# A change to a kernel

A Trainium2 kernel in raw Bass for eight cores. Each change is traced through the code before it is run; then its result is given, and at the end why.

## The kernel

This version passes the check below. Parts that the changes do not touch are left out, as marked.

~~~python
from contextlib import ExitStack
import numpy as np
import concourse.bass as bass
from concourse import mybir
F32 = mybir.dt.float32
F32R = mybir.dt.float32r
BF16 = mybir.dt.bfloat16
F16 = mybir.dt.float16
U32 = mybir.dt.uint32
ALU = mybir.AluOpType
ACT = mybir.ActivationFunctionType
AX_X = mybir.AxisListType.X
AX_XY = mybir.AxisListType.XY
P = 128
HEADS = 32
EPS = 1e-5
CLIP = 1e-5
QMAX = 127.0
ROUND = 1.5 * 2.0 ** 23
# ... lines 20 to 26 stand in the diff
HIGH_BITS = 0xFFFFF000
EXPONENT = 0x7F800000
def at_least(eng, sem, value):
    if value > 0:
        eng.wait_ge(sem, value)
class Steps:
    def __init__(self, eng, sem, base):
        self.eng, self.sem, self.count = eng, sem, base
    def then(self, ins):
        self.count += 1
        ins.then_inc(self.sem, 1)
        self.eng.wait_ge(self.sem, self.count)
def some(steps, n):
    for _ in range(n):
        if next(steps, 0) == 0:
            return
def build(nc, x, ctxT, pos, g_xattn, g_ffn, Wq, Wkv, Wout, bout, w1T_in, b1, ln_g, ln_b, w2T_in, b2, out):
    NT, S, D = x.shape
    KC = ctxT.shape[2]
    F = ln_g.shape[0]
    HD = D // HEADS
    assert S == P and HD == 16 and D == 512
    KD, KF = D // P, F // P
# ... lines 50 to 53 left out
    PAIRS = HEADS // 2
    NOC = 4
# ... lines 56 to 58 left out
    SOFTMAX_SCALE = float(1.0 / np.sqrt(np.float32(HD)))
    with ExitStack() as keep:
        def sb(name, shape, dt=F32):
            return keep.enter_context(nc.sbuf_tensor(name, shape, dt))
        def sem(name):
            return keep.enter_context(nc.semaphore(name))
        identf, identb, identh = sb("identf", [P, P]), sb("identb", [P, P], BF16), sb("identh", [P, P], F16)
        ones = sb("ones", [P, P])
        sel = sb("sel", [P, HEADS], BF16)
        neg_half, minus_round = sb("neg_half", [P, 1]), sb("minus_round", [P, 1])
        is_lo, not_lo = sb("is_lo", [P, 1]), sb("not_lo", [P, 1])
        w1T, w2T = sb("w1T", [P, KD, F], BF16), sb("w2T", [P, KF, D], BF16)
        Wq_sb, Wkv_sb, Wo_sb = sb("Wq_sb", [P, KD, D]), sb("Wkv_sb", [P, KC, 2 * D]), sb("Wo_sb", [P, KD, D])
        b1s = sb("b1s", [P, 512], F32R)
        bout_row, b2_row = sb("bout_row", [P, D]), sb("b2_row", [P, D])
        gates, tgate = sb("gates", [P, 2]), sb("tgate", [P, 2])
        wsum, sw, inv_sw = sb("wsum", [P, 2 * NW]), sb("sw", [P, 2]), sb("inv_sw", [P, 2])
        dq2_row = sb("dq2_row", [P, 1])
        posT = sb("posT", [P, NT, AXES])
# ... lines 78 to 86 stand in the diff
        neg_mu1, rs1 = sb("neg_mu1", [P, NT]), sb("rs1", [P, NT])
        xn_mem = sb("xn_mem", [P, 2, D])
        xn = [xn_mem[:, n, :] for n in range(2)]
        xT, aT, cT = sb("xT", [P, KD, P]), sb("aT", [P, KD, P]), sb("cT", [P, NT, KC, P])
        QT, KT = ([sb(f"{name}{n}", [P, PAIRS, P], F16) for n in range(2)] for name in ("QT", "KT"))
        v_sb = [sb(f"v_sb{n}", [P, HEADS, 2 * HD]) for n in range(2)]
        neg_max, nm, mT = sb("neg_max", [P, HEADS]), sb("nm", [P, 2, 2, HEADS], BF16), sb("mT", [P, P], BF16)
# ... lines 94 to 100 stand in the diff
        f2 = {n: sb(f"f2_{n}", [P, NT]) for n in ("sum", "neg_mu", "var", "rstd", "ms", "rms", "clip", "scale",
                                                  "mul", "dq")}
        amax2, ssq2 = sb("amax2", [P, NT, 2]), sb("ssq2", [P, NT, 2])
        x1n = sb("x1n", [P, D])
        b1f, b1h = sb("b1f", [P, D]), x1n
# ... lines 106 to 109 left out
        pv_mem = sb("pv_mem", [P, 4, D])
        zqT_mem = sb("zqT_mem", [P, NT * KC * P])
        stage = [sb(f"stage{n}", [P, CW]) for n in range(2 * NW - 1)]
        rope_c = [rope_mem[:, n, :] for n in range(2)]
        rope_s = [rope_mem[:, 2 + n, :] for n in range(2)]
        roped = rope_c
        halves = [halves_mem[:, 2 * n:2 * n + 2, :].rearrange("p c n -> p (c n)").bitcast(F16)
                  .rearrange("p (h s d) -> p h s d", h=HEADS, s=4) for n in range(2)]
        HI, LO = (slice(0, 3, 2), slice(0, 2)), (1, 2)
# ... lines 119 to 128 left out
        banks = keep.enter_context(nc.psum_tensor("bank", [P, 8, 512], F32))
        bank = [banks[:, n, :] for n in range(8)]
        bS, bO, bR = bank[0:2], bank[2:4], bank[4:8]
        shifted_octet, score_octet = banks[:, 0:2, :], banks[:, 5:7, :]
# ... lines 133 to 151 stand in the diff
        s_ln1, s_rs1, s_xn, s_xb = sem("s_ln1"), sem("s_rs1"), sem("s_xn"), sem("s_xb")
        s_xTp, s_xT = sem("s_xTp"), sem("s_xT")
        s_q, s_k, s_v = sem("s_q"), sem("s_k"), sem("s_v")
        s_rope, s_roped, s_qhi, s_qlo = sem("s_rope"), sem("s_roped"), sem("s_qhi"), sem("s_qlo")
        s_stk, s_stc, s_vs = sem("s_stk"), [sem("s_stc_act"), sem("s_stc_dve")], sem("s_vs")
        s_S, s_max, s_nm, s_mTp, s_mT = (sem(n) for n in ("s_S", "s_max", "s_nm", "s_mTp", "s_mT"))
        s_ST, s_exp, s_PV, s_oT, s_oq = (sem(n) for n in ("s_ST", "s_exp", "s_PV", "s_oT", "s_oq"))
        s_rden, s_norm, s_aTp, s_aT = (sem(n) for n in ("s_rden", "s_norm", "s_aTp", "s_aT"))
        s_o, s_x1 = sem("s_o"), sem("s_x1")
        s_ln2, s_rs2, s_x1n, s_amax1, s_q1, s_inv, s_hi3 = (sem(n) for n in ("s_ln2", "s_rs2", "s_x1n", "s_amax1",
                                                                            "s_q1", "s_inv", "s_hi3"))
        s_xq, s_xqTp, s_xqT, s_r3T, s_xb2 = (sem(n) for n in ("s_xq", "s_xqTp", "s_xqT", "s_r3T", "s_xb2"))
        s_h, s_silu, s_gelu, s_mu3, s_var3, s_rs3 = (sem(n) for n in ("s_h", "s_silu", "s_gelu", "s_mu3", "s_var3",
                                                                     "s_rs3"))
        s_z1, s_z, s_amax3, s_ssq, s_rms3, s_qz, s_dq2 = (sem(n) for n in ("s_z1", "s_z", "s_amax3", "s_ssq", "s_rms3",
                                                                          "s_qz", "s_dq2"))
        s_inv_sw = sem("s_inv_sw")
        s_zq, s_zqTp, s_zqT, s_y, s_out = ([sem("s_zq_pool"), sem("s_zq_dve")], sem("s_zqTp"), [sem("s_zqT_act"), sem("s_zqT_dve")],
                                           sem("s_y"), sem("s_out"))
        STK = 4
        BY_ACT = (0, 1, 3, 4, 5, 7)
# ... lines 173 to 178 stand in the diff
            m = (q - NW) * (KF // NW)
            return w2T[:, m:m + KF // NW, :].rearrange("p c n -> p (c n)")
        def integers(t, first, n):
            return t[:, first:first + n].bitcast(F16)[:, 0:2 * n:2]
        def lane(t, n):
            return t[:, n:n + 1]
        with nc.Block() as block:
# ... lines 186 to 194 stand in the diff
                    sp.dma_start(rows[:, t, :], x[t, :, :]).then_inc(s_x[t], 16)
                sp.dma_start(raw[0], w1T_in[:, 0, :]).then_inc(s_load[0], 16)
                sp.dma_start(gates[:, 0:1], g_xattn.partition_broadcast(P)).then_inc(s_gates, 16)
                sp.dma_start(gates[:, 1:2], g_ffn.partition_broadcast(P)).then_inc(s_gates, 16)
                for q in range(1, NW):
                    sp.dma_start(raw[q], w1T_in[:, q, :]).then_inc(s_load[q], 16)
                sp.dma_start(bout_row[:, :], bout.partition_broadcast(P)).then_inc(s_bout, 16)
                sp.dma_start(b2_row[:, :], b2.partition_broadcast(P)).then_inc(s_bout, 16)
                sp.wait_ge(s_b1z, 1)
# ... lines 204 to 206 left out
                sp.dma_start(Wo_sb[:, :, :], Wout).then_inc(s_mat[2], 16)
                for q in range(NW, 2 * NW):
                    sp.dma_start(raw[q], w2T_in[:, q - NW, :]).then_inc(s_load[q], 16)
# ... lines 210 to 217 left out
            def _(pe):
                def product(dst, lhsT, W, cols, signal):
                    chunks = len(lhsT)
                    for c in range(chunks):
                        ins = pe.matmul(dst, lhsT[c], W[:, c, cols], start=(c == 0), stop=(c == chunks - 1))
                        if c == chunks - 1:
                            ins.then_inc(signal, 1)
                        yield
                def rows_transposed(t):
                    pe.wait_ge(s_xn, t + 1)
                    at_least(pe, s_xT, t)
                    if t == 2:
                        pe.wait_ge(s_mT, 1)
                    if t == 3:
                        pe.wait_ge(s_scale, 1)
                    for j in range(KD):
                        ins = pe.transpose(bR[0][:, P * j:P * j + P], xn[t % 2][:, P * j:P * j + P], identf[:, :])
# ... lines 235 to 240 stand in the diff
                    if t == 3:
                        pe.wait_ge(s_rope, 5)
                    yield from product(q_bank[t][:, :], [xT[:, c, :] for c in range(KD)], Wq_sb, slice(0, D), s_q)
                def keys(t):
                    pe.wait_ge(s_mat[1], 16)
                    pe.wait_ge(s_ctx, 16)
                    if t > 1:
                        pe.wait_ge(s_max, NOC * t)
                    yield from product(k_bank[t][:, :], [cT[:, t, c, :] for c in range(KC)], Wkv_sb, slice(0, D), s_k)
                def values(t):
# ... lines 251 to 290 stand in the diff
                    pe.wait_ge(s_nm, 2 * t + 2)
                    pe.wait_ge(s_xT, min(t + 2, NT))
                    if t == 1:
# ... lines 294 to 296 left out
                    pe.transpose(bR[0][:, :].bitcast(BF16)[:, 0:P],
                                 nm[:, :, :, :].rearrange("p a b h -> p (a b h)"), identb[:, :]).then_inc(s_mTp, 1)
                def shifted(t, j):
# ... lines 300 to 306 stand in the diff
                            head = slice(64 * i, 64 * i + 64)
                            pe.matmul(bS[i][:, P * p:P * p + P], KT[t % 2][head, 4 * j + p, :],
                                      QT[t % 2][head, 4 * j + p, :], start=True, stop=False)
                        for i in range(2):
                            head, n = slice(64 * i, 64 * i + 64), 8 * j + 4 * i + p
                            ins = pe.matmul(bS[i][:, P * p:P * p + P], sel[head, n:n + 1].broadcast_to([64, P]),
                                            mT[head, :], start=False, stop=True)
                    ins.then_inc(s_ST, 1)
                def weighted_values(t, j):
                    pe.wait_ge(s_exp, t * NOC + j + 1)
                    if j == 0:
                        pe.wait_ge(s_vs, t + 1)
                        at_least(pe, s_norm, t)
                        if t == 0:
                            pe.wait_ge(s_rope, 3)
# ... lines 322 to 326 left out
                    for i in range(2):
                        k = 2 * j + i
                        for p in range(4):
                            ins = pe.matmul(bO[k // 4][32 * p:32 * p + 32, P * (k % 4):P * (k % 4) + P],
# ... lines 331 to 333 left out
                def tokens_back(t, half):
                    pe.wait_ge(s_oT, 2 * t + half + 1)
                    for j in range(4):
                        ins = pe.transpose(bO[half][:, P * j:P * j + P], oT[half][:, P * j:P * j + P], identf[:, :])
                    ins.then_inc(s_oq, 1)
                def attention_transposed(t):
                    pe.wait_ge(s_norm, t + 1)
                    for j in range(KD):
                        ins = pe.transpose(bO[1][:, P * j:P * j + P], attn[:, P * j:P * j + P], identf[:, :])
# ... lines 343 to 353 left out
                def quantised_row(t):
# ... lines 355 to 361 left out
                    src = integers(x1n, 0, D)
# ... lines 363 to 367 left out
                def hidden(t):
                    for n in range(NF):
# ... lines 370 to 386 left out
                        for kc in range(KD):
                            ins = pe.matmul(dst[:, :], xqT[:, t, kc, :], w1T[:, kc, 512 * n:512 * n + 512],
# ... lines 389 to 391 left out
                def hidden_rows(t, half):
# ... lines 393 to 395 left out
                    for j in range(8):
                        m = 8 * half + j
                        ins = pe.transpose(bO[half][:, :].bitcast(F16)[:, P * j:P * j + P],
                                           integers(z[t], P * m, P), identh[:, :])
                    ins.then_inc(s_zqTp, 1)
                def ffn_out(t, half):
# ... lines 402 to 406 left out
                    for m in range(8 * half, 8 * half + 8):
                        ins = pe.matmul(bS[t % 2][:, :], zqT[:, m, :], w2T[:, m, :], start=(m == 0),
                                        stop=(m == KF - 1))
                    if half == 1:
                        ins.then_inc(s_y, 1)
                def awake(times, where):
                    for _ in range(times):
                        pe.matmul(where[:, 0:P], identf[:, :], identf[:, :], start=True, stop=True)
# ... lines 415 to 440 stand in the diff
                    values_next = values(r)
                    outp = out_projection(b - 1) if b else iter(())
                    queries_next = queries(n)
# ... lines 444 to 476 left out
                    keys_next = keys(n)
# ... lines 478 to 543 left out
                for t in range(NT):
# ... lines 545 to 547 left out
                    else:
                        awake(6, bS[1])
                    hidden_rows(t, 0)
                    hidden_rows(t, 1)
                    if t > 1:
                        awake(3, bR[0])
                    ffn_out(t, 0)
# ... lines 555 to 562 stand in the diff
                    act.activation(abs_junk[BY_ACT.index(q) % 2], raw[q], ACT.Abs,
                                   accum_out=wsum[:, q:q + 1]).then_inc(s_wsum[1], 1)
                def ternary(q):
# ... lines 566 to 572 left out
                def rows_out(t):
                    act.wait_ge(s_xTp, t + 1)
                    at_least(act, s_q, t)
                    act.activation(xT[:, :, :].rearrange("p c n -> p (c n)"), bR[0][:, :],
# ... lines 577 to 583 stand in the diff
                                   .broadcast_to([P, HEADS, 2, HD]), ACT.Copy).then_inc(s_qhi, 1)
                def values(t):
                    act.wait_ge(s_v, t + 1)
                    act.wait_ge(s_one, 2)
                    at_least(act, s_PV, NOC * (t - 1))
                    act.activation(v_sb[t % 2][:, :, 0:HD], v_bank[t][:, :].rearrange("p (h d) -> p h d", d=HD),
                                   ACT.Copy).then_inc(s_vs, 1)
                def stack_out(t, n):
# ... lines 592 to 598 stand in the diff
                    act.activation(probs[j % 2], shifted_octet, ACT.Exp,
                                   scale=e_scale[:, t:t + 1]).then_inc(s_exp, 1)
                def values_out(t, half):
                    act.wait_ge(s_PV, t * NOC + 2 * half + 2)
                    at_least(act, s_oq, 2 * (t - 1) + half + 1)
                    act.activation(oT[half], bO[half][:, :], ACT.Copy).then_inc(s_oT, 1)
                def attention_out(t):
                    act.wait_ge(s_aTp, t + 1)
                    at_least(act, s_o, t)
                    act.activation(aT[:, :, :].rearrange("p c n -> p (c n)"), bO[1][:, :],
                                   ACT.Copy).then_inc(s_aT, 1)
# ... lines 610 to 615 left out
                def gelu(t):
                    act.wait_ge(s_silu, NF * (t + 1))
                    act.activation(hid[t], hid[t], ACT.Gelu,
                                   accum_out=lane(f2["sum"], t)).then_inc(s_gelu, 1)
# ... lines 620 to 627 left out
                def variance(t):
                    act.wait_ge(s_mu3, t + 1)
                    junk_free()
                    act.activation(junk, hid[t], ACT.Square, bias=lane(f2["neg_mu"], t),
                                   accum_out=lane(f2["var"], t)).then_inc(s_var3, 1)
                    junk_uses["variance"] += 1
                def squares(t):
                    for half in range(2):
# ... lines 636 to 638 left out
                        act.activation(junk[:, HF * half:HF * half + HF], z[t][:, HF * half:HF * half + HF],
                                       ACT.Square, accum_out=ssq2[:, t, half:half + 1]).then_inc(s_ssq, 1)
                    junk_uses["squares"] += 2
                def integers_out(t):
                    act.wait_ge(s_zqTp, 2 * t + 1)
                    at_least(act, s_y, t)
                    act.activation(zqT[:, 0:8, :].rearrange("p c n -> p (c n)"), bO[0][:, :].bitcast(F16), ACT.Copy,
                                   bias=-F16_BASE).then_inc(s_zqT[0], 1)
                def silu_row(t):
                    for n in range(NF):
# ... lines 649 to 666 stand in the diff
                chunk_sum(1)
                chunk_sum(3)
                for b in range(NT - 2):
# ... lines 670 to 749 left out
            def _(pool):
# ... lines 751 to 753 left out
                def rounded(q):
# ... lines 755 to 759 left out
                    pool.tensor_scalar(whole_numbers[q], raw[q], lane(sw, q // NW), ROUND, ALU.mult,
                                       ALU.add).then_inc(s_round, 1)
# ... lines 762 to 765 left out
                def plus_bout(t):
                    pool.wait_ge(s_xn, t + 1)
                    pool.wait_ge(s_gbias, 1)
                    pool.tensor_tensor(rows[:, t, :], rows[:, t, :], bout_row[:, :], ALU.add).then_inc(s_xb, 1)
                def rotated(t, n):
                    pool.wait_ge(s_rope, 2 * t + n + 1)
# ... lines 772 to 778 stand in the diff
                def ffn_norms(t):
                    step = Steps(pool, s_rs2, RS2_STEPS * t)
                    pool.wait_ge(s_ln2, 2 * t + 2)
                    var, rstd, ms = mv2[:, t, 1:2], lane(f1["rstd"], t), lane(f1["ms"], t)
                    step.then(pool.tensor_scalar(lane(f1["neg_mu"], t), mv2[:, t, 0:1], -1.0, 1.0, ALU.mult, ALU.mult))
# ... lines 784 to 816 left out
                for n in range(2):
                    pool.memset(v_sb[n][:, :, HD:2 * HD], 1.0).then_inc(s_one, 1)
                pool.wait_ge(s_consts, 5)
# ... lines 820 to 825 left out
                deviations(0, 1)
                normalised(0)
                for n in range(2):
# ... lines 829 to 838 stand in the diff
                rotated(1, 1)
                low_half(1, 0)
                low_half(1, 1)
# ... lines 842 to 885 left out
            def _(dve):
                def chunk_sum(q):
                    dve.wait_ge(s_load[q], 16)
                    dve.tensor_reduce(wsum[:, q:q + 1], raw[q], AX_X, ALU.add,
                                      apply_absolute_value=True).then_inc(s_wsum[0], 1)
                def scale(n):
                    dve.wait_ge(s_tot, n + 1)
                    dve.tensor_reduce(lane(inv_sw, n), bR[0][:, 0:NW], AX_X, ALU.add).then_inc(s_inv_sw, 1)
# ... lines 894 to 897 left out
                    dve.reciprocal(lane(sw, n), lane(inv_sw, n)).then_inc(s_scale, 1)
                def rotate(t, n):
                    src, cs, sn, ready = ((q_bank[t], cs_q, sn_q, s_q), (k_bank[t], cs_k, sn_k, s_k))[n]
# ... lines 901 to 907 stand in the diff
                    dve.tensor_tensor(view(rope_s[n]), view(src[:, :])[:, :, :, ::-1],
                                      sn[:, t, :, :].unsqueeze(1).broadcast_to([P, HEADS, NANG, 2]),
                                      ALU.mult).then_inc(s_rope, 1)
                def stack_out(t, n):
# ... lines 912 to 922 stand in the diff
                    dve.wait_ge(s_max, NOC * (t + 1))
                    dve.tensor_copy(nm[:, :, 0, :], twice).then_inc(s_nm, 1)
                    dve.wait_ge(s_nm, 2 * t + 1)
                    dve.tensor_tensor(nm[:, :, 1, :], twice, nm[:, :, 0, :], ALU.subtract).then_inc(s_nm, 1)
                def maxima_out(t):
                    dve.wait_ge(s_mTp, t + 1)
                    at_least(dve, s_ST, NOC * t)
                    dve.tensor_copy(mT[:, :], bR[0][:, :].bitcast(BF16)[:, 0:P]).then_inc(s_mT, 1)
                def normalise(t):
# ... lines 932 to 936 left out
                    for half in range(2):
                        dve.wait_ge(s_rden, 2 * t + half + 1)
                        for o in range(2):
                            src = bO[half][:, :].rearrange("p (j o q e) -> p j o q e", j=2, o=2, q=4)[:, :, o, :, 0:HD]
# ... lines 941 to 944 left out
                            ins = dve.tensor_tensor(dst, src, den.unsqueeze(3).broadcast_to([P, 2, 4, HD]), ALU.mult)
# ... lines 946 to 956 left out
                def row_factors(t):
# ... lines 958 to 977 left out
                    dve.tensor_tensor(parts[:, :, 1], inv_dq.broadcast_to([P, NF]), parts[:, :, 0],
                                      ALU.subtract).then_inc(s_inv, 1)
                def row_integers_out(t):
                    dve.wait_ge(s_xqTp, t + 1)
                    dve.tensor_scalar(xqT[:, t, :, :].rearrange("p c n -> p (c n)"),
                                      bQ[t][:, :].bitcast(F16)[:, 0:KD * P], F16_BASE, None,
                                      ALU.subtract).then_inc(s_xqT, 1)
                    dve.tensor_copy(r3T[:, t, :], bQ[t][:, 256:256 + P]).then_inc(s_r3T, 1)
                def centred(t):
# ... lines 987 to 993 stand in the diff
                        dve.wait_ge(s_PV, NOC * NT)
                    if t == 3:
                        dve.wait_ge(s_tern, 2 * NW)
                    zt = z[t]
                    dve.scalar_tensor_tensor(zt[:, :], hid[t], lane(f2["neg_mu"], t), g_row[:, :], ALU.add,
# ... lines 999 to 1009 left out
                def normed_maxima(t):
                    zt = z[t]
                    for half in range(2):
                        dve.wait_ge(s_z, 2 * t + half + 1)
                        dve.tensor_reduce(amax2[:, t, half:half + 1], zt[:, HF * half:HF * half + HF], AX_X, ALU.max,
                                          apply_absolute_value=True).then_inc(s_amax3, 1)
# ... lines 1016 to 1032 left out
                def result(t):
# ... lines 1034 to 1036 left out
                    dve.scalar_tensor_tensor(rows[:, t, :], bS[t % 2][:, :], lane(f2["dq"], t), rows[:, t, :],
                                             ALU.mult, ALU.add).then_inc(s_out, 1)
                dve.memset(ones[:, :], 1.0).then_inc(s_consts, 1)
                dve.memset(neg_half[:, :], -0.5).then_inc(s_consts, 1)
                dve.memset(minus_round[:, :], -ROUND).then_inc(s_consts, 1)
# ... lines 1042 to 1044 left out
                dve.tensor_copy(identb[:, :], identf[:, :]).then_inc(s_consts, 1)
                dve.tensor_copy(identh[:, :], identf[:, :]).then_inc(s_consts, 1)
                dve.wait_ge(s_consts, 5)
                def statistics(t):
                    dve.wait_ge(s_x[t], 16)
# ... lines 1050 to 1067 stand in the diff
                        trig.then(dve.tensor_scalar(turn[:, :, :], ang[:, :, :], turns, ROUND, ALU.mult, ALU.add))
                    else:
                        trig.then(dve.tensor_scalar(turn[:, :, :], ang[:, :, :], shift, turns, ALU.add, ALU.mult))
                        trig.then(dve.tensor_scalar(turn[:, :, :], turn[:, :, :], ROUND, None, ALU.add))
                    trig.then(dve.tensor_scalar(turn[:, :, :], turn[:, :, :], ROUND, None, ALU.subtract))
                    trig.then(dve.scalar_tensor_tensor(dst[:, :, :], turn[:, :, :], -TWO_PI_HI, ang[:, :, :],
                                                       ALU.mult, ALU.add))
                    trig.then(dve.scalar_tensor_tensor(dst[:, :, :], turn[:, :, :], -TWO_PI_LO, dst[:, :, :],
                                                       ALU.mult, ALU.add))
                    if shift != 0.0:
                        trig.then(dve.tensor_scalar(dst[:, :, :], dst[:, :, :], shift, None, ALU.add))
# ... lines 1079 to 1108 stand in the diff
                dve.tensor_tensor(sn_k[:, :, :, :].rearrange("p t f e -> p t (f e)"),
                                  sinT[:, :, :, :].rearrange("p t f e -> p t (f e)"),
                                  c_rec[:, :].unsqueeze(2).broadcast_to([P, NT, 2 * NANG]),
                                  ALU.mult).then_inc(s_cs, 1)
# ... lines 1113 to 1122 stand in the diff
                for j in range(NOC):
                    maximum(0, j)
                maxima_cut(0)
# ... lines 1126 to 1211 left out
def kernel(x, ctx_1024, fside_BxSx2_0, g_xattn, g_ffn, L0_xattn_Wq, L0_xattn_Wkv, L0_xattn_Wout, L0_xattn_bout,
# ... lines 1213 to 1215 left out
    B, S, D = x.shape
    NT = B // CORES
    DC, F = ctx_1024.shape[2], L0_ffn_w1.shape[0]
# ... lines 1219 to 1231 left out
    for core in range(CORES):
# ... lines 1233 to 1246 left out
~~~

## The check

Each version is built for the chip and then run in the instruction-level simulator with its race detector on. The run must end, and the outputs must be finite and agree with the reference within bounds. A version can fail by a data race, a semaphore race, a deadlock, NaN or inf, wrong values, a read of memory that it has not written, or a refusal by the build. The simulator fills memory that was never written with NaN and refuses most reads of bytes that still belong to an earlier tile. The race detector takes semaphore waits and drains, with what follows from them, as order. Queue order serves between TensorE's matmuls and transposes, except in the row-tile case below; on another engine it does not order a compute instruction's write after an earlier compute instruction's read, whatever the distance. It also counts as data races, when nothing orders them, two engines on one PSUM bank and 32-partition quadrant, reads included; two matmuls from different row tiles of one tiling mode into one bank and quadrant; and two Pool instructions in which different Q7 cores both read or both write the same 16 partitions, the cores being counted from each operand's start partition. A wait on an engine's compute instruction covers its earlier compute instructions. Most reads of SBUF or PSUM bytes last written under another tensor's name are refused, padding included.

## Change 1, to the kernel above

~~~diff
--- before.py
+++ after.py
@@ -20,7 +20,7 @@
 F16_BASE = 1536.0
 ROUND_F16 = ROUND + 0x6600
 TINY = 1e-18
-RANGE = 16.0
+RANGE_Q, RANGE_K = 2048.0, 32768.0
 ROPE_BASE = 10000.0
 TWO_PI_HI = 6.28125
 TWO_PI_LO = 2.0 * np.pi - 6.28125
@@ -78,9 +78,8 @@
         cosT, sinT = sb("cosT", [P, NT, NANG]), sb("sinT", [P, NT, NANG, 2])
         cs_q, sn_q = sb("cs_q", [P, NT, NANG]), sb("sn_q", [P, NT, NANG, 2])
         cs_k, sn_k = sb("cs_k", [P, NT, NANG]), sb("sn_k", [P, NT, NANG, 2])
-        big, big_pow = (sb(n, [P, 2 + NT]) for n in ("big", "big_pow"))
-        big_rec, q_unscale = sb("big_rec", [P, 2 + NT]), sb("q_unscale", [P, 1])
-        big_top = sb("big_top", [P, 1])
+        top, ssq, norm_pow = sb("top", [P, NT + 1]), sb("ssq", [P, NT + 3]), sb("norm_pow", [P, 2 + NT])
+        norm_rec, q_unscale = sb("norm_rec", [P, 2 + NT]), sb("q_unscale", [P, 1])
         c_pow, c_rec, e_scale = sb("c_pow", [P, NT]), sb("c_rec", [P, NT]), sb("e_scale", [P, NT])
         rows = sb("rows", [P, NT, D])
         st1, mv1 = sb("st1", [P, NT, 6]), sb("mv1", [P, NT, 2])
@@ -94,7 +93,7 @@
         rden, attn = sb("rden", [P, HEADS]), sb("attn", [P, D])
         ang, turn, red, redc = (attn[:, NT * NANG * n:NT * NANG * (n + 1)].rearrange("p (t a) -> p t a", t=NT)
                                 for n in range(4))
-        table_probe = sb("table_probe", [P, 1])
+        table_probe = sb("table_probe", [P, 2])
         st2, mv2 = sb("st2", [P, NT, 6]), sb("mv2", [P, NT, 2])
         f1 = {n: sb(f"f1_{n}", [P, NT]) for n in ("neg_mu", "rstd", "amax", "ms", "rms", "clip", "scale", "mul",
                                                   "dq", "inv_dq")}
@@ -133,19 +132,24 @@
         q_bank, k_bank, v_bank = [bR[1], bO[0], bR[3], bR[3]], [bR[2], bO[1], bR[1], bR[1]], [bR[3], bR[2], bR[2], bR[2]]
         bQ, bH = [bR[3], bR[0], bS[0], bS[1]], [bR[2], bR[3], bR[0], bR[1]]
         o_bank = [bO[1], bO[1], bR[1], bO[1]]
-        NB = 2 + NT
-        big_rows, big_all = bS[0], bS[1]
+        stk_bank = [[bS[0], bS[1], bR[1], bR[2]]] + [[bR[1], bR[2], bR[1], bR[2]]] * (NT - 1)
+        first_octets = [score_octet, shifted_octet, score_octet, shifted_octet]
+        NN = 2 + NT
+        norm_all = bS[1]
+        square_junk = [pv_mem[:, n, :].bitcast(BF16) for n in range(2)]
         s_pos, s_ctx, s_gates, s_bout, s_b1 = (sem(n) for n in ("s_pos", "s_ctx", "s_gates", "s_bout", "s_b1"))
         s_rows = [sem("s_row_g"), sem("s_row_b")]
         s_x = [sem(f"s_xload{t}") for t in range(NT)]
         s_mat = [sem(f"s_mat_{n}") for n in ("q", "k", "o", "v")]
+        s_wq2 = sem("s_wq2")
         s_load = [sem(f"s_load{q}") for q in range(2 * NW)]
         s_store = sem("s_store")
         s_ident, s_consts, s_sel, s_trigstep, s_red, s_trig = (sem(n) for n in ("s_ident", "s_consts", "s_sel",
                                                                                "s_trigstep", "s_red", "s_trig"))
         s_b1z, s_b1step, s_b1f, s_b1s = sem("s_b1z"), sem("s_b1step"), sem("s_b1f"), sem("s_b1s")
-        s_big, s_bigT, s_bigtop, s_bigall, s_tab, s_cs = (sem(n) for n in ("s_big", "s_bigT", "s_bigtop", "s_bigall",
-                                                                          "s_tab", "s_cs"))
+        s_top, s_ssq_act, s_ssq_dve, s_norms, s_tab, s_cs = (sem(n) for n in ("s_top", "s_ssq_act", "s_ssq_dve",
+                                                                             "s_norms", "s_tab", "s_cs"))
+        s_roped_k0, s_klo0, s_root = sem("s_roped_k0"), sem("s_klo0"), sem("s_root")
         s_wsum = [sem("s_wsum_dve"), sem("s_wsum_act")]
         s_tot, s_scale, s_round, s_tern = sem("s_tot"), sem("s_scale"), sem("s_round"), sem("s_tern")
         s_gbias, s_zero, s_one = sem("s_gbias"), sem("s_zero"), sem("s_one")
@@ -173,6 +177,16 @@
         def wait_sum(eng, q):
             act = q in BY_ACT
             eng.wait_ge(s_wsum[act], sum((p in BY_ACT) == act for p in range(q + 1)))
+        def wait_roped(eng, t, n):
+            if (t, n) == (0, 1):
+                eng.wait_ge(s_roped_k0, 1)
+            else:
+                eng.wait_ge(s_roped, 2 * t + n if t else 1)
+        def wait_low(eng, t, n):
+            if (t, n) == (0, 1):
+                eng.wait_ge(s_klo0, 1)
+            else:
+                eng.wait_ge(s_qlo, 2 * t + n if t else 1)
         def ternary_place(q):
             if q < NW:
                 return w1T[:, q, :]
@@ -186,9 +200,8 @@
             @block.sync
             def _(sp):
                 sp.dma_start(rows[:, 0, :], x[0, :, :]).then_inc(s_x[0], 16)
-                sp.dma_start(Wq_sb[:, :, :], Wq).then_inc(s_mat[0], 16)
-                sp.dma_start(cT[:, :, :, :], ctxT).then_inc(s_ctx, 16)
-                sp.dma_start(Wkv_sb[:, :, 0:D], Wkv[:, :, 0:D]).then_inc(s_mat[1], 16)
+                sp.dma_start(Wq_sb[:, 0:2, :], Wq[:, 0:2, :]).then_inc(s_mat[0], 16)
+                sp.dma_start(Wq_sb[:, 2:4, :], Wq[:, 2:4, :]).then_inc(s_wq2, 16)
                 sp.dma_start(rows[:, 1, :], x[1, :, :]).then_inc(s_x[1], 16)
                 sp.dma_start(Wkv_sb[:, :, D:2 * D], Wkv[:, :, D:2 * D]).then_inc(s_mat[3], 16)
                 for t in range(2, NT):
@@ -235,6 +248,8 @@
                     ins.then_inc(s_xTp, 1)
                 def queries(t):
                     pe.wait_ge(s_mat[0], 16)
+                    if t > 0:
+                        pe.wait_ge(s_wq2, 16)
                     pe.wait_ge(s_xT, t + 1)
                     if t == 2:
                         pe.wait_ge(s_vs, 1)
@@ -251,40 +266,46 @@
                     pe.wait_ge(s_mat[3], 16)
                     at_least(pe, s_max, NOC * t)
                     yield from product(v_bank[t][:, :], [cT[:, t, c, :] for c in range(KC)], Wkv_sb, slice(D, 2 * D), s_v)
-                def maxima_of_weights_transposed():
-                    pe.wait_ge(s_big, 3)
-                    pe.transpose(big_rows[0:NB, 0:P], big[:, :], identf[:, :]).then_inc(s_bigT, 1)
-                def maxima_of_weights_everywhere():
-                    pe.wait_ge(s_bigtop, 1)
-                    pe.matmul(big_all[:, 0:NB], big_top[0:NB, 0:1].broadcast_to([NB, P]), identf[0:NB, 0:NB],
-                              start=True, stop=True).then_inc(s_bigall, 1)
+                def norms_everywhere():
+                    pe.wait_ge(s_ssq_act, 2)
+                    pe.wait_ge(s_ssq_dve, 1)
+                    pe.wait_ge(s_consts, 5)
+                    pe.matmul(norm_all[:, 0:NN], ones[:, :], ssq[:, 0:NN], start=True, stop=False)
+                    pe.matmul(norm_all[:, 0:1], ones[:, :], ssq[:, NN:NN + 1], start=False,
+                              stop=True).then_inc(s_norms, 1)
                 def stack_chunk(t, n):
                     pe.wait_ge(s_qhi, 2 * t + n // 2 + 1)
-                    pe.wait_ge(s_qlo, 2 * t + n // 2 + 1)
-                    if n == 0:
+                    wait_low(pe, t, n // 2)
+                    if t == 0:
+                        pe.wait_ge(s_rope, 2)
+                        if n == 1:
+                            pe.wait_ge(s_tab, 1)
+                    elif n == 0:
                         pe.wait_ge(s_rope, 2 * t + 2)
                         at_least(pe, s_max, NOC * t)
                     elif n == 1:
                         pe.wait_ge(s_rope, 2 * t + 2)
-                        if t > 0:
-                            pe.wait_ge(s_vs, t + 1)
+                        pe.wait_ge(s_vs, t + 1)
                     else:
                         pe.wait_ge(s_stc[n % 2], 2 * t + 1)
                     for m in range(8):
                         pair = 8 * (n % 2) + m
                         src = halves[n // 2][:, 2 * pair:2 * pair + 2, :, :].rearrange("p h s d -> p (h s d)")
-                        ins = pe.transpose(bR[1 + n % 2][:, :].bitcast(F16)[:, P * m:P * m + P], src, identh[:, :])
+                        ins = pe.transpose(stk_bank[t][n][:, :].bitcast(F16)[:, P * m:P * m + P], src, identh[:, :])
                     ins.then_inc(s_stk, 1)
                 def score(t, j):
                     if j == 0:
                         pe.wait_ge(s_stc[0], 2 * t + 2)
                         pe.wait_ge(s_stc[1], 2 * t + 2)
+                    elif t == 0:
+                        at_least(pe, s_max, j - 1)
                     else:
                         pe.wait_ge(s_max, t * NOC + j)
+                    octet = first_octets[j] if t == 0 else score_octet
                     for p in range(4):
                         for i in range(2):
                             head = slice(64 * i, 64 * i + 64)
-                            ins = pe.matmul(bR[1 + i][:, P * p:P * p + P], QT[t % 2][head, 4 * j + p, :],
+                            ins = pe.matmul(octet[:, i, P * p:P * p + P], QT[t % 2][head, 4 * j + p, :],
                                             KT[t % 2][head, 4 * j + p, :], start=True, stop=True)
                     ins.then_inc(s_S, 1)
                 def maxima_transposed(t):
@@ -300,7 +321,8 @@
                     if j == 0:
                         pe.wait_ge(s_mT, t + 1)
                     if t == 0 and j == 0:
-                        pe.wait_ge(s_tab, 4)
+                        pe.wait_ge(s_sel, 3)
+                        pe.wait_ge(s_max, NOC)
                     at_least(pe, s_exp, t * NOC + j)
                     for p in range(4):
                         for i in range(2):
@@ -415,26 +437,28 @@
                 pe.wait_ge(s_ident, 2)
                 pe.wait_ge(s_consts, 5)
                 rows_transposed(0)
-                some(queries(0), KD)
-                keys_next = keys(0)
+                some(keys(0), 99)
+                queries_next = queries(0)
+                some(queries_next, 2)
+                pe.wait_ge(s_wq2, 16)
+                some(queries_next, 1)
+                norms_everywhere()
+                some(queries_next, 99)
+                rows_transposed(1)
+                some(values(0), 99)
+                queries_next = queries(1)
+                some(queries_next, 3)
+                for n in range(4):
+                    stack_chunk(0, n)
+                score(0, 0)
+                score(0, 1)
+                some(queries_next, 99)
+                keys_next = keys(1)
+                score(0, 2)
                 some(keys_next, 1)
-                maxima_of_weights_transposed()
-                maxima_of_weights_everywhere()
+                score(0, 3)
                 some(keys_next, 99)
-                some(values(0), 99)
-                rows_transposed(1)
-                some(queries(1), 99)
-                stack_chunk(0, 0)
-                stack_chunk(0, 1)
-                keys_next = keys(1)
-                some(keys_next, 1)
-                stack_chunk(0, 2)
-                some(keys_next, 99)
-                stack_chunk(0, 3)
-                awake(4, bS[0])
-                for j in range(NOC):
-                    score(0, j)
-                    awake(4 if j < 3 else 8, bS[0])
+                awake(6, bR[0])
                 maxima_transposed(0)
                 for b in range(NT - 2):
                     r, n = b + 1, b + 2
@@ -555,8 +579,8 @@
                     ffn_out(t, 1)
             @block.scalar
             def _(act):
-                def fetch_table(func):
-                    act.activation(table_probe[:, :], neg_half[:, :], func)
+                def fetch_table(func, n):
+                    act.activation(table_probe[:, n:n + 1], neg_half[:, :], func)
                 def chunk_sum(q):
                     act.wait_ge(s_load[q], 16)
                     at_least(act, s_wsum[1], BY_ACT.index(q) - 1)
@@ -577,7 +601,7 @@
                                    ACT.Copy).then_inc(s_xT, 1)
                 def high_half(t, n):
                     act.wait_ge(s_zero, 2)
-                    act.wait_ge(s_roped, 2 * t + n + 1)
+                    wait_roped(act, t, n)
                     at_least(act, s_stk, STK * (t - 1) + 2 * n + 2)
                     act.activation(halves[n][:, :, HI[n], :],
                                    roped[n].rearrange("p (h d) -> p h d", d=HD).unsqueeze(2)
@@ -592,7 +616,7 @@
                     act.wait_ge(s_stk, STK * t + n + 1)
                     at_least(act, s_ST, NOC * (t - 1))
                     act.activation((QT if n < 2 else KT)[t % 2][:, 0:8, :].rearrange("p c n -> p (c n)"),
-                                   bR[1][:, :].bitcast(F16), ACT.Copy).then_inc(s_stc[0], 1)
+                                   stk_bank[t][n][:, :].bitcast(F16), ACT.Copy).then_inc(s_stc[0], 1)
                 def exponential(t, j):
                     act.wait_ge(s_ST, t * NOC + j + 1)
                     at_least(act, s_PV, t * NOC + j - 1)
@@ -649,18 +673,28 @@
                         silu(t, n)
                 with nc.allow_non_contiguous_dma("two positions a token"):
                     act.dma_start(posT[:, :, :], pos).then_inc(s_pos, 16)
+                act.dma_start(Wkv_sb[:, :, 0:D], Wkv[:, :, 0:D]).then_inc(s_mat[1], 16)
+                act.dma_start(cT[:, :, :, :], ctxT).then_inc(s_ctx, 16)
+                act.wait_ge(s_consts, 5)
+                fetch_table(ACT.Sin, 0)
                 rows_out(0)
+                act.wait_ge(s_mat[1], 16)
+                act.activation(square_junk[0].rearrange("p (c n) -> p c n", c=KC), Wkv_sb[:, :, 0:D], ACT.Square,
+                               accum_out=ssq[:, 1:2]).then_inc(s_ssq_act, 1)
                 act.wait_ge(s_red, 1)
                 act.activation(sinT[:, :, :, 1], red[:, :, :], ACT.Sin).then_inc(s_trig, 1)
                 act.activation(sinT[:, :, :, 0], red[:, :, :], ACT.Sin, scale=-1.0).then_inc(s_trig, 1)
                 act.activation(cosT[:, :, :], redc[:, :, :], ACT.Sin).then_inc(s_trig, 1)
-                fetch_table(ACT.Exp)
-                values(0)
+                act.wait_ge(s_mat[0], 16)
+                act.activation(square_junk[1].rearrange("p (c n) -> p c n", c=2), Wq_sb[:, 0:2, :], ACT.Square,
+                               accum_out=ssq[:, 0:1]).then_inc(s_ssq_act, 1)
+                fetch_table(ACT.Exp, 1)
                 rows_out(1)
                 high_half(0, 0)
                 high_half(0, 1)
                 stack_out(0, 0)
                 stack_out(0, 2)
+                values(0)
                 act.wait_ge(s_gates, 16 * 2)
                 act.activation(tgate[:, :], gates[:, :], ACT.Tanh).then_inc(s_trig, 1)
                 chunk_sum(0)
@@ -772,7 +806,7 @@
                     pool.tensor_tensor(roped[n], rope_c[n], rope_s[n], ALU.add).then_inc(s_roped, 1)
                 def low_half(t, n):
                     pool.wait_ge(s_qhi, 2 * t + n + 1)
-                    pool.wait_ge(s_roped, 2 * t + n + 1)
+                    wait_roped(pool, t, n)
                     pool.tensor_tensor(halves[n][:, :, LO[n], :], roped[n].rearrange("p (h d) -> p h d", d=HD),
                                        halves[n][:, :, 0, :], ALU.subtract).then_inc(s_qlo, 1)
                 RS2_STEPS, RMS3_STEPS = 7, 3
@@ -829,10 +863,11 @@
                     pool.memset(halves[n][:, :, 3, :], 0.0).then_inc(s_zero, 1)
                 deviations(1, 2)
                 normalised(1)
+                pool.wait_ge(s_tab, 1)
+                pool.tensor_tensor(norm_rec[:, :], norm_pow[:, :], neg_half[:, :].broadcast_to([P, NN]),
+                                   ALU.pow).then_inc(s_root, 1)
                 rotated(0, 0)
-                rotated(0, 1)
                 low_half(0, 0)
-                low_half(0, 1)
                 deviations(2, 3)
                 normalised(2)
                 rotated(1, 0)
@@ -901,7 +936,8 @@
                     def view(row):
                         return row.rearrange("p (h f e) -> p h f e", f=NANG, e=2)
                     dve.wait_ge(ready, t + 1)
-                    at_least(dve, s_qlo, 2 * (t - 1) + n + 1)
+                    if t > 0:
+                        wait_low(dve, t - 1, n)
                     dve.tensor_tensor(view(rope_c[n]), view(src[:, :]),
                                       cs[:, t, :].unsqueeze(1).unsqueeze(3).broadcast_to([P, HEADS, NANG, 2]),
                                       ALU.mult)
@@ -912,11 +948,12 @@
                     dve.wait_ge(s_stk, STK * t + n + 1)
                     at_least(dve, s_ST, NOC * (t - 1))
                     dve.tensor_copy((QT if n < 2 else KT)[t % 2][:, 8:16, :].rearrange("p c n -> p (c n)"),
-                                    bR[2][:, :].bitcast(F16)).then_inc(s_stc[1], 1)
+                                    stk_bank[t][n][:, :].bitcast(F16)).then_inc(s_stc[1], 1)
                 def maximum(t, j):
                     dve.wait_ge(s_S, t * NOC + j + 1)
                     dve.tensor_reduce(neg_max[:, 8 * j:8 * j + 8],
-                                      score_octet.rearrange("p i (a n) -> p (i a) n", n=P),
+                                      (first_octets[j] if t == 0 else score_octet)
+                                      .rearrange("p i (a n) -> p (i a) n", n=P),
                                       AX_X, ALU.max, negate=True).then_inc(s_max, 1)
                 def maxima_cut(t):
                     twice = neg_max[:, :].unsqueeze(1).broadcast_to([P, 2, HEADS])
@@ -987,7 +1024,7 @@
                     dve.wait_ge(s_mu3, t + 1)
                     if t == 0:
                         dve.wait_ge(s_rows[0], 16)
-                        dve.wait_ge(s_qlo, 2 * NT)
+                        wait_low(dve, NT - 1, 1)
                     if t == 1:
                         dve.wait_ge(s_stk, STK * NT)
                     if t == 2:
@@ -1050,18 +1087,12 @@
                     step = Steps(dve, s_ln1, 2 * t)
                     step.then(dve.bn_stats(st1[:, t, :], rows[:, t, :]))
                     dve.bn_aggr(mv1[:, t, :], st1[:, t, :]).then_inc(s_ln1, 1)
+                statistics(0)
                 dve.wait_ge(s_pos, 16)
                 trig = Steps(dve, s_trigstep, 0)
                 for j in range(HALF):
                     freq = float(np.float32(ROPE_BASE) ** np.float32(-j / HALF))
                     trig.then(dve.tensor_scalar(ang[:, :, j::HALF], posT[:, :, :], freq, None, ALU.mult))
-                pick = Steps(dve, s_sel, 0)
-                pick.then(dve.tensor_tensor(sel[:, :], identb[:, 0:32], identb[:, 32:64], ALU.add))
-                pick.then(dve.tensor_tensor(sel[:, :], sel[:, :], identb[:, 64:96], ALU.add))
-                pick.then(dve.tensor_tensor(sel[:, :], sel[:, :], identb[:, 96:128], ALU.add))
-                pick.then(dve.tensor_copy(is_lo[:, :], sel[:, 2:3]))
-                pick.then(dve.tensor_scalar(not_lo[:, :], sel[:, 2:3], -1.0, 1.0, ALU.mult, ALU.add))
-                statistics(0)
                 turns = float(1 / (2 * np.pi))
                 for shift, dst in ((0.0, red), (float(np.pi / 2), redc)):
                     if shift == 0.0:
@@ -1079,30 +1110,29 @@
                     lim = 3.1415925
                     trig.then(dve.tensor_scalar(dst[:, :, :], dst[:, :, :], lim, -lim, ALU.min, ALU.max))
                 dve.sem_inc(s_red, 1)
-                dve.wait_ge(s_mat[0], 16)
-                dve.tensor_reduce(big[:, 0:1], Wq_sb[:, :, :], AX_XY, ALU.max,
-                                  apply_absolute_value=True).then_inc(s_big, 1)
                 dve.wait_ge(s_ctx, 16)
-                dve.tensor_reduce(big[:, 2:2 + NT], cT[:, :, :, :].rearrange("p t c n -> p t (c n)"), AX_X, ALU.max,
-                                  apply_absolute_value=True).then_inc(s_big, 1)
-                dve.wait_ge(s_mat[1], 16)
-                dve.tensor_reduce(big[:, 1:2], Wkv_sb[:, :, 0:D], AX_XY, ALU.max,
-                                  apply_absolute_value=True).then_inc(s_big, 1)
-                dve.wait_ge(s_bigT, 1)
-                dve.tensor_reduce(big_top[0:NB, :], big_rows[0:NB, 0:P], AX_X, ALU.max).then_inc(s_bigtop, 1)
+                dve.tensor_reduce(top[:, 0:NT], cT[:, :, :, :].rearrange("p t c n -> p t (c n)"), AX_X, ALU.max,
+                                  apply_absolute_value=True).then_inc(s_top, 1)
+                dve.wait_ge(s_wq2, 16)
+                dve.tensor_reduce(top[:, NT:NT + 1], Wq_sb[:, 2:4, :], AX_XY, ALU.max,
+                                  apply_absolute_value=True).then_inc(s_top, 1)
+                dve.wait_ge(s_top, 2)
+                dve.scalar_tensor_tensor(ssq[:, 2:NT + 3], top[:, :], 2.0 * D, top[:, :], ALU.mult,
+                                         ALU.mult).then_inc(s_ssq_dve, 1)
                 statistics(1)
                 tab = Steps(dve, s_tab, 0)
-                dve.wait_ge(s_bigall, 1)
-                tab.then(dve.tensor_scalar(big_pow[:, :], big_all[:, 0:NB], TINY, None, ALU.max))
-                tab.then(dve.tensor_single_scalar(big_pow[:, :].bitcast(U32), big_pow[:, :].bitcast(U32), EXPONENT,
+                dve.wait_ge(s_norms, 1)
+                tab.then(dve.tensor_scalar(norm_pow[:, :], norm_all[:, 0:NN], TINY * TINY, None, ALU.max))
+                dve.wait_ge(s_root, 1)
+                tab.then(dve.tensor_single_scalar(norm_rec[:, :].bitcast(U32), norm_rec[:, :].bitcast(U32), EXPONENT,
                                                   ALU.bitwise_and))
-                tab.then(dve.reciprocal(big_rec[:, :], big_pow[:, :]))
+                tab.then(dve.reciprocal(norm_pow[:, :], norm_rec[:, :]))
                 dve.wait_ge(s_trig, 3)
-                dve.tensor_scalar(cs_q[:, :, :], cosT[:, :, :], big_rec[:, 0:1], RANGE, ALU.mult,
+                dve.tensor_scalar(cs_q[:, :, :], cosT[:, :, :], norm_rec[:, 0:1], RANGE_Q, ALU.mult,
                                   ALU.mult).then_inc(s_cs, 1)
-                dve.tensor_scalar(sn_q[:, :, :, :], sinT[:, :, :, :], big_rec[:, 0:1], RANGE, ALU.mult,
+                dve.tensor_scalar(sn_q[:, :, :, :], sinT[:, :, :, :], norm_rec[:, 0:1], RANGE_Q, ALU.mult,
                                   ALU.mult).then_inc(s_cs, 1)
-                tab.then(dve.tensor_scalar(c_rec[:, :], big_rec[:, 2:2 + NT], big_rec[:, 1:2], RANGE, ALU.mult,
+                tab.then(dve.tensor_scalar(c_rec[:, :], norm_rec[:, 2:2 + NT], norm_rec[:, 1:2], RANGE_K, ALU.mult,
                                            ALU.mult))
                 dve.tensor_tensor(cs_k[:, :, :], cosT[:, :, :],
                                   c_rec[:, :].unsqueeze(2).broadcast_to([P, NT, NANG]), ALU.mult).then_inc(s_cs, 1)
@@ -1113,10 +1143,22 @@
                 dve.wait_ge(s_cs, 4)
                 rotate(0, 0)
                 rotate(0, 1)
-                tab.then(dve.tensor_scalar(c_pow[:, :], big_pow[:, 2:2 + NT], big_pow[:, 1:2], None, ALU.mult))
-                tab.then(dve.tensor_scalar(q_unscale[:, :], big_pow[:, 0:1], SOFTMAX_SCALE / (RANGE * RANGE), None,
+                dve.wait_ge(s_rope, 2)
+                dve.tensor_tensor(roped[1], rope_c[1], rope_s[1], ALU.add).then_inc(s_roped_k0, 1)
+                tab.then(dve.tensor_scalar(c_pow[:, :], norm_pow[:, 2:2 + NT], norm_pow[:, 1:2], None, ALU.mult))
+                tab.then(dve.tensor_scalar(q_unscale[:, :], norm_pow[:, 0:1], SOFTMAX_SCALE / (RANGE_Q * RANGE_K), None,
                                            ALU.mult))
                 tab.then(dve.tensor_scalar(e_scale[:, :], c_pow[:, :], q_unscale[:, 0:1], None, ALU.mult))
+                dve.wait_ge(s_qhi, 2)
+                dve.wait_ge(s_roped_k0, 1)
+                dve.tensor_tensor(halves[1][:, :, LO[1], :], roped[1].rearrange("p (h d) -> p h d", d=HD),
+                                  halves[1][:, :, 0, :], ALU.subtract).then_inc(s_klo0, 1)
+                pick = Steps(dve, s_sel, 0)
+                pick.then(dve.tensor_tensor(sel[:, :], identb[:, 0:32], identb[:, 32:64], ALU.add))
+                pick.then(dve.tensor_tensor(sel[:, :], sel[:, :], identb[:, 64:96], ALU.add))
+                pick.then(dve.tensor_tensor(sel[:, :], sel[:, :], identb[:, 96:128], ALU.add))
+                pick.then(dve.tensor_copy(is_lo[:, :], sel[:, 2:3]))
+                pick.then(dve.tensor_scalar(not_lo[:, :], sel[:, 2:3], -1.0, 1.0, ALU.mult, ALU.add))
                 statistics(2)
                 stack_out(0, 1)
                 stack_out(0, 3)
~~~

### Trace

1. The hunks in order:
 - `RANGE` becomes `RANGE_Q`, `RANGE_K`.
 - `big*` buffers become `top [P,NT+1]`, `ssq [P,NT+3]`, `norm_pow` and `norm_rec` `[P,NT+2]`; `table_probe` gets two columns.
 - `stk_bank`, `first_octets`, `norm_all = bS[1]` and `square_junk` in `pv_mem` appear.
 - Semaphores `s_wq2`, `s_top`, `s_ssq_act`, `s_ssq_dve`, `s_norms`, `s_roped_k0`, `s_klo0`, `s_root` replace four; helpers `wait_roped` and `wait_low` appear.
 - Wq is loaded in two DMAs; the K half of Wkv and ctx move to the ACT queue.
 - PE: norms product, stack banks, score octets, new opening order, awake on `bR[0]`.
 - ACT: table fetches, two Squares, `values(0)` later.
 - Pool: a pow; `rotated(0,1)` and `low_half(0,1)` leave for DVE.
 - DVE: norm tables, k rotation and low half, `pick` later, `statistics(0)` earlier.

2. Loads. `s_mat[0]` and `s_wq2` take one 16 each, as do `s_mat[1]` and `s_ctx`, so no count mixes two DMAs. `queries(0)` takes two chunks under `s_mat[0]`, then PE has `pe.wait_ge(s_wq2, 16)` before chunk 2. The ACT Square of Wq reads `0:2` under `s_mat[0]`; DVE reads `2:4` under `s_wq2`. `keys(0)` waits for both of its loads. Covered.

3. Square outputs. `pv_mem[:, n, :]` has 512 fp32, so 1024 bf16. The second view is 2 x 512 and fits `Wq_sb[:, 0:2, :]`. The first is `KC` by 1024/KC and must match KC x 512, so KC must be 2. Is it? The printed lines do not give the context's size. `zqT_mem` has NT*KC*P words while `zqT` holds 16 x 128 two-byte values, that is 1024 words; with NT = 4, KC = 2 fits exactly. The shapes agree on that reading. The accumulator outputs are fp32.

4. Does `pv_mem` have another early user? The views `probs` and perhaps `abs_junk` or a `raw` place stand in lines left out. Later ACT writes follow `stack_out(0, 0)`, which waits for `s_stk`; chunk 0 waits for `s_rope` 2, DVE rotates after `s_norms`, and PE gives that after `s_ssq_act` 2. Both Squares are therefore complete before any ACT write after that point. A DMA place in `pv_mem` cannot be excluded from the printed lines, and none shows one.

5. Is `ssq` fully written? ACT writes columns 1 and 0, DVE writes `2:NT+3`, that is 2 to 6. The product reads 0 to 5, then column 6 into output column 0 with `start=False`. Per the Trainium skill's page on PSUM, the first matmul cleared and set the bits, so the second adds; no other group is open in `bS[1]`. `queries(0)` stays open in `bR[1]`, another bank. `ones` is covered by `s_consts` 5.

6. The tables. `norm_pow` is the clamped square sum (tab 1). Pool waits for `s_tab` 1 and raises it to -0.5 into `norm_rec`; DVE waits for `s_root`, masks to the exponent (tab 2), and writes `norm_pow` as the reciprocal (tab 3). The overwrite of `norm_pow` follows Pool's read through `s_root`. `neg_half` is written before `s_consts` 5, for which Pool waits. 1e-36 is a normal fp32 number.

7. Can fp16 overflow? A normalised row has norm at most sqrt(512) = 22.63, so q is at most 22.63 x 2048 = 46341 after the Frobenius division, below 65504, and rotation keeps the pair norm. K is at most 32768. The context estimate uses 1024 x max squared for 256 elements, which only raises the bound. Too small? Typical q is some tens before the power-of-two floor. K is about 18 for ordinary data and a few units after the floor, so its low half near 1e-3 is still representable. `q_unscale` divides by `RANGE_Q * RANGE_K`, and `c_pow` restores the powers. The scale cancels.

8. Counts on `s_roped` and `s_qlo`. Pool now gives 1 for (0,0), 2 for (1,0), 3 for (1,1) and 7 for (3,1). The helpers ask 1, 2, 3 and 2*3+1 = 7; (0,1) goes to the DVE semaphores. `rotate(1, 0)` waits for `s_qlo` 1 and `rotate(1, 1)` for `s_klo0` 1. The ACT read of `roped[1]` precedes `s_klo0` through `s_qhi` 2. All agree.

9. DVE's k rotation. It waits for `s_rope` 2 before adding `rope_c[1]` and `rope_s[1]`; the low half waits for `s_qhi` 2 and `s_roped_k0`. It writes index 2 of `halves[1]`, while HI is 0 and 1 and the zeros are in 3. Pool's next write there waits for `s_qhi` 4, and ACT's `high_half(1, 1)` waits for `s_stk` 4, which follows `s_klo0`. Ordered.

10. Stack banks at t = 0: chunks 0 to 3 in `bS[0]`, `bS[1]`, `bR[1]`, `bR[2]`. Chunk 1 waits for `s_tab` 1, so DVE has read `norm_all`. Chunks 2 and 3 replace q and k banks; `s_rope` 2 covers their readers. At t = 1 the list returns to `bR[1]`, `bR[2]` with the `s_max` 4, `s_vs` 2 and `s_stc` waits. ACT takes 0 and 2, DVE 1 and 3, from the same list.

11. Scores. `score(0, 0)` writes banks 5 and 6 after both `s_stc` reach 2. `score(0, 1)` writes banks 0 and 1, evacuated under those same waits. `score(0, 2)` waits for `s_max` 1 and `score(0, 3)` for 2, matching the previous reader of each octet. DVE reads the same list. The two row tiles keep separate banks. `shifted(0, 0)` waits for `s_max` 4.

12. Open groups: `queries(1)` in `bO[0]` and `keys(1)` in `bO[1]` touch no stack or score bank. `awake(6, bR[0])` follows `queries(1)`, which waited for `s_xT` 2, so ACT's read of `bR[0]` is complete. `values(0)` on ACT leaves `bR[3]` untouched until `queries(2)` waits for `s_vs` 1.

13. Is there a cycle? Norms need ACT's Squares, which need `s_red`, and DVE reaches that without PE. Pool needs `s_ln1` for tile 1; DVE issues `statistics(1)` before waiting for `s_norms`. Then `s_tab` 1, `s_root`, tables, rotations, `high_half`, low halves, chunks. ACT's `rows_out(1)` needs `s_q` 1 and PE's second transpose; PE gives both before the chunks. No ring.

14. `pick` is later. A Pool wait for `s_sel` before its pow or first `rotated` would hang; those Pool lines are partly left out. The printed reader `shifted` waits for `s_sel` 3. `e_scale` is complete at tab 7, before DVE's `maxima_out`, which `exponential` follows through `s_ST`. `table_probe` uses separate columns, and ACT waits for `s_consts` 5 before reading `neg_half`.

15. No fault appears in the printed lines. The riskiest new access is the first scores in banks 0 and 1, closed by the two `s_stc` waits and `at_least(pe, s_max, j - 1)`. Residual doubt rests on the users of `pv_mem` and `s_sel` in omitted lines. The forecast is a pass.

Verdict before the run: it passes the check (chance of passing: 79 in 100).

### Result

The version passed the check.

## Why change 1 passed

A near version failed with a data race:

~~~text
PsumBankConflict: PSUM bank conflict (core 0): PE WRITE(bank) and the earlier Activation READ(bank) both use PSUM bank 7, partitions 0-31, and nothing orders them: the earlier instruction is Activation instruction #17 and engine PE is only synchronized with Activation instructions through #16.
Prior Instruction I-1489 : ACT Activation wait:S[s_one]>=2 out=[dt.float32@v_sb0_set:[[1024, 128], [32, 32], [1, 16]]] in=[dt.float32@bank_set+3584:[[4096, 128], [1, 512]], 0, 1, 0] func=ActivationFunctionType.Copy  update:S[s_vs]++1
[cut]
~~~

From that version to this one:

~~~diff
--- before.py
+++ after.py
@@ -459,5 +459,5 @@
                 score(0, 3)
                 some(keys_next, 99)
-                awake(6, bR[3])
+                awake(6, bR[0])
                 maxima_transposed(0)
                 for b in range(NT - 2):
~~~

The riskiest choice is the bank for the idle matmuls after `score(0, 3)`. The change moves ACT's `values(0)` behind `stack_out(0, 2)`. By then the latest ACT instruction that PE has waited for is the one behind `score(0, 0)`'s `pe.wait_ge(s_stc[0], 2)`, which covers up to `stack_out(0, 2)`; nothing printed before `awake` waits for `s_vs`.

`v_bank[0]` is `bR[3]`, bank 7. The near version wrote there with `awake(6, bR[3])`. Its message names ACT #17, a Copy out of bank 7 that raises `s_vs`, while PE was synchronised only through #16.

This version uses `awake(6, bR[0])`, bank 4. ACT's last earlier read there is `rows_out(1)`; `queries(1)` has already waited for `s_xT` 2. `maxima_transposed(0)` then writes bank 4 on PE too, after `pe.wait_ge(s_xT, min(t + 2, NT))`. The first printed PE reuse of bank 7, `queries(2)`, has `pe.wait_ge(s_vs, 1)`.

The deciding rule is that two engines on one PSUM bank and quadrant need an order. It comes from the message and from the Trainium skill's page on PSUM, which reports error status and wrong reads on trn2 for accesses that coincide. The near version on a chip: not run.

The trace in hindsight. The forecast was right. Step 12 decided it, through `awake` on `bR[0]` after `s_xT` 2, though it did not note how little of ACT PE had waited for. Its "`values(0)` on ACT leaves `bR[3]` untouched" is false: `values(0)` reads that bank, and it is PE that stays off it.

Step 7's "K is about 18" is false for Gaussian data with KC = 2: 16 x 32768 / (362 x 362 x 3.0) is about 1.3 before the floors, 3.0 being the usual largest magnitude of 256 values, so not "a few units after the floor".

Steps 3 and 7 rested on inferred sizes; 4 and 14 on left-out lines. The pass settles, for the simulator, the `pv_mem` and `s_sel` doubts.

To carry over. When an evacuation is moved later on its engine, check every PE write to its bank, warm-up matmuls included, for a wait that covers the evacuation's new place in that engine's order.
